# A change to a kernel

A Trainium2 kernel in raw Bass. Each change is traced through the code before it is run; then its result is given, and at the end why.

## The inputs

From the reference program:

~~~python
kernel_name = 'mk_xattn_ffn_d1_seqx_r8_a53ef8'
~~~

The reference program's inputs, by name, type and shape:

~~~text
x: float32 [16, 256, 128]
ctx_1024: float32 [16, 64, 128]
mask_BxS2_ik0: int32 [16, 64]
L0_xattn_Wq: float32 [128, 128]
L0_xattn_Wk: float32 [128, 128]
L0_xattn_Wv: float32 [128, 128]
L0_xattn_Wo: float32 [128, 128]
L0_ffn_gate_w: float32 [8, 128]
L0_ffn_wi_gate: float32 [8, 512, 128]
L0_ffn_wi_up: float32 [8, 512, 128]
L0_ffn_wo: float32 [8, 128, 512]
~~~

## The kernel

This version passes the check below. Parts that the changes do not touch are left out, as marked.

~~~python
from contextlib import ExitStack
import concourse.bass as bass
import numpy as np
from concourse import mybir
F32 = mybir.dt.float32
F32R = mybir.dt.float32r
BF16 = mybir.dt.bfloat16
I32 = mybir.dt.int32
ALU = mybir.AluOpType
ACT = mybir.ActivationFunctionType
AX = mybir.AxisListType
P = 128
B, LQ, LK, D = 16, 256, 64, 128
HEADS, DPH = 16, 8
GROUPS, HG = 4, 4
TOKENS = B * LQ
TILES = TOKENS // P
E, F, TOPK = 8, 512, 2
CAP = int(TOKENS / E * 1.25)
ESLOTS = TOPK * CAP
SLOTS = E * ESLOTS
STILES = ESLOTS // P
ROW = 132
EPS = 1e-5
BIG = float(2.0 ** 127)
SCALE = DPH ** -0.5
ONE_ROW = 96
NROW = ONE_ROW + 1 + HEADS
FT = F // P
CHUNKS = [(0, 4), (4, 3), (7, 3)]
KBUF = 4
VROW = 2 * 144
BLOCKS = [(0, 4), (4, 4), (8, 2), (10, 2), (12, 1), (13, 1), (14, 1), (15, 1)]
ROUTED = {first + n + 2: m for m, (first, n) in enumerate(BLOCKS)}
POINTS = [(0, 1), (2, 3), (4, 5), (6, 7), (8, 9), (10, 11), (), (), (), (12, 13), (14, 15), (16, 17, 18, 19, 20, 21)]
SENDS = {8: 3, 9: 3, 10: 2, 11: 3, 12: 3, 13: 3, 14: 3, 15: 3, 16: 3, 17: 2, 18: 2, 19: 2}
PLACED = 16 * 4 * HG
C_IDENT = 0
C_KMASK = C_IDENT + P
C_VMASK = C_KMASK + GROUPS * HG
C_REV = C_VMASK + 2 * P
C_BASE = C_REV + E
C_LIMIT = C_BASE + TOPK * E
C_TRASH = C_LIMIT + TOPK
C_TOKEN = C_TRASH + TILES * TOPK
C_TRI = C_TOKEN + TILES
NCONST = C_TRI + P
# ... lines 48 to 73 left out
def program(nc, x, ctx, mask, wq, wk, wv, wo, gate, wgu, wdn, const, empty, zeros, out):
    slots = nc.dram_tensor("slots", [SLOTS + TOPK * TOKENS, ROW], F32, kind="Internal").ap()
    x_t = x.rearrange("(t p) d -> p t d", p=P)
    out_t = out[0:TOKENS, :].rearrange("(t p) d -> p t d", p=P)
    with ExitStack() as stack:
        def sb(name, shape, dt=F32, where=stack):
            return where.enter_context(nc.sbuf_tensor(name, shape, dt))
        def sem(name):
            return stack.enter_context(nc.semaphore(name))
        X = sb("X", [P, TILES, D])
        C = sb("C", [P, NCONST])
        W_RAW = [sb(f"w_raw{v}", [P, 2 * F + FT * D]) for v in range(2)]
        W_HI = [sb(f"w_hi{v}", [P, 2 * F], F32R) for v in range(2)]
        W_LO = [sb(f"w_lo{v}", [P, 2 * F], F32R) for v in range(2)]
        XL = [sb(f"xl{v}", [P, STILES, ROW]) for v in range(2)]
        IDX = [sb(f"idx{v}", [P, STILES], I32) for v in range(2)]
        part1 = ExitStack()
        def s1(name, shape, dt=F32):
            return sb(name, shape, dt, part1)
        TRI = s1("tri", [P, P], BF16)
        ONES = s1("ones", [P, P], BF16)
        CTX = s1("ctx", [P, B, LK])
        CTXM = s1("ctxm", [P, B, LK])
        CTX_HI = s1("ctx_hi", [P, B * LK], F32R)
        CTX_LO = s1("ctx_lo", [P, B * LK], F32R)
        MASKI = s1("maski", [P, B, LK], I32)
        MASKF = s1("maskf", [P, B, LK])
        ANY = s1("any", [P, B])
        NW = D + GROUPS * 96
        WQK = s1("wqk", [P, NW])
        WQK_HI = s1("wqk_hi", [P, NW], F32R)
        WQK_LO = s1("wqk_lo", [P, NW], F32R)
        SEL_HI = s1("sel_hi", [P, GROUPS, 3, 32], F32R)
        SEL_LO = s1("sel_lo", [P, GROUPS, 3, 32], F32R)
        WV = s1("wv", [P, D])
        WO = s1("wo", [P, D])
        GATE = s1("gate", [P, E])
        KC = s1("kc", [P, B, GROUPS, LK])
        V2 = s1("v2", [P, B, VROW])
        STATS = s1("stats", [P, TILES, 6])
        MV = s1("mv", [P, TILES, 2])
        VE = s1("ve", [P, TILES])
        RSTD = s1("rstd", [P, TILES])
        HALF = s1("half", [P, TILES])
        XN = [s1(f"xn{v}", [P, 2, D]) for v in range(2)]
        XT_HI = [s1(f"xt_hi{v}", [P, LQ], F32R) for v in range(2)]
        XT_LO = [s1(f"xt_lo{v}", [P, LQ], F32R) for v in range(2)]
        Q_HI = s1("q_hi", [P, LQ], F32R)
        Q_LO = s1("q_lo", [P, LQ], F32R)
        QS = [s1(f"qs{v}", [P, GROUPS, LQ], F32R) for v in range(2)]
        KS = s1("ks", [P, KBUF, GROUPS, HG * LK], F32R)
        MNEG = [s1(f"mneg{v}", [P, 2, 1 + HEADS]) for v in range(2)]
        PROBS = [s1(f"probs{v}", [P, GROUPS, 2, LQ]) for v in range(2)]
        LOGD = s1("logd", [P, LQ])
        GUESS = s1("guess", [P, LQ])
        ERR = s1("err", [P, LQ])
        RNEG = s1("rneg", [P, LQ])
        AT = s1("at", [P, LQ])
# ... lines 132 to 135 left out
        RALL = s1("rall", [P, TILES, ROW])
        X2T = [s1(f"x2t{v}", [P, LQ]) for v in range(2)]
        LOGIT = s1("logit", [P, TILES, E])
# ... lines 139 to 141 left out
        TOP = s1("top", [P, 8, TOPK])
        CODE = s1("code", [P, 8, TOPK])
        OH = s1("oh", [P, 8, TOPK, E], BF16)
        SEEN = s1("seen", [P, TOPK * E], BF16)
        ADDED = s1("added", [P, TOPK * E])
        DELTA = s1("delta", [P, 8])
        EXPD = s1("expd", [P, 8])
        DEN = s1("den", [P, 8])
        LIMIT = s1("limit", [P, 8, TOPK])
        PAST = s1("past", [P, 8, TOPK], I32)
        TRASH = s1("trash", [P, TILES, TOPK], I32)
        SLOT = s1("slot", [P, TILES, TOPK], I32)
        part1.close()
        part2 = ExitStack()
        def s2(name, shape, dt=F32):
            return sb(name, shape, dt, part2)
        EX_HI = [s2(f"ex_hi{v}", [P, ESLOTS], F32R) for v in range(2)]
        EX_LO = [s2(f"ex_lo{v}", [P, ESLOTS], F32R) for v in range(2)]
        SG = [s2(f"sg{v}", [P, 512]) for v in range(2)]
        H = [s2(f"h{v}", [P, FT, 512]) for v in range(2)]
        YS = [s2(f"ys{v}", [P, 4, D]) for v in range(2)]
        part2.close()
        BANK = [stack.enter_context(nc.psum_tensor(f"bank{i}", [P, 512], F32)) for i in range(8)]
        MX, ST, QP, DEN_PS, M0, M1 = BANK[0:2], BANK[2:4], BANK[4], BANK[5], BANK[6], BANK[7]
        OUT_PS = ST[1]
        RANKS = DEN_PS[:, LQ:2 * LQ]
        K_PS = [MX[0], MX[1], QP, DEN_PS]
        GATE_PS, UP_PS, TB, Y_PS = BANK[0:2], BANK[2:4], BANK[4:6], BANK[6:8]
        const_in, mask_in, ctx_in, w_in = sem("const_in"), sem("mask_in"), sem("ctx_in"), sem("w_in")
        x_in = [sem(f"x_in{q}") for q in range(4)]
        ext_in, wqk_in = sem("ext_in"), sem("wqk_in")
        filled = sem("filled")
        raw_in = [sem(f"raw_in{v}") for v in range(2)]
        setup = sem("setup")
# ... lines 176 to 194 left out
        rk_used, slot_ready = sem("rk_used"), sem("slot_ready")
        sent = [sem(f"sent{v}") for v in range(2)]
        xl_in = [sem(f"xl_in{v}") for v in range(2)]
        w_hi_ready, w_ready = sem("w_hi_ready"), sem("w_ready")
        tb_full, ex_hi_ready, ex_ready, idx_ready = sem("tb_full"), sem("ex_hi_ready"), sem("ex_ready"), sem("idx_ready")
        g_full, u_full = sem("g_full"), sem("u_full")
        sg_ready, h_ready, dn_full, y_ready = sem("sg_ready"), sem("h_ready"), sem("dn_full"), sem("y_ready")
        returned = [sem(f"returned{v}") for v in range(2)]
        spare_in, stored = sem("spare_in"), sem("stored")
        IDENT = C[:, C_IDENT:C_IDENT + P]
        KMASK = C[:, C_KMASK:C_VMASK]
        VMASK = C[:, C_VMASK:C_REV].rearrange("p (s g c) -> p s g c", s=2, g=GROUPS)
        def over_batches(eng, step):
            for i in range(-1, B + 4):
                step(0, i)
        def has(it, off, ahead):
            return not isinstance(it, int) or 0 <= off + ahead < B
        def wait(eng, s, value):
            if not isinstance(value, int) or value > 0:
                eng.wait_ge(s, value)
        def held(eng, value):
            return value if isinstance(value, int) else eng.to_reg(value)
        def over_experts(eng, pair):
            pair(0, False)
            with eng.Fori(1, E // 2 - 1) as it:
                pair(it, False)
            pair(E // 2 - 1, True)
        RETURNS = [[sum(CHUNKS[m % 3][1] for m in range(n) if m % 2 == w) for w in range(2)] for n in range(7)]
        block = stack.enter_context(nc.Block())
        @block.sync
        def _(sp):
            sp.dma_start(MASKI[:].rearrange("p b k -> p (b k)"),
                         mask.rearrange("b k -> (b k)").rearrange("(a n) -> a n", a=1).to_broadcast([P, B * LK])
                         ).then_inc(mask_in, 16)
# ... lines 229 to 231 left out
            sp.dma_start(X[:, 0:8, :], x_t[:, 0:8, :]).then_inc(x_in[0], 16)
            sp.dma_start(C[:], const).then_inc(const_in, 16)
            sp.dma_start(WV[:], wv).then_inc(w_in, 16)
            for q in range(1, 4):
# ... lines 236 to 245 left out
            for v in range(2):
                sp.dma_start(W_RAW[v][:, 0:2 * F], wgu[v]).then_inc(raw_in[v], 16)
                sp.dma_start(W_RAW[v][:, 2 * F:], wdn[v]).then_inc(raw_in[v], 16)
            sp.wait_ge(k_used, 8)
            sp.wait_ge(ext_in, 64)
            def place_keys(j):
                b = slice(2 * j, 2 * j + 2)
                to = slice(2 * j % KBUF, 2 * j % KBUF + 2)
                done = keys_in[j % 2]
                sp.wait_ge(st_full, 4 * (2 * j - 2))
                for part in range(4):
                    for h in range(HG):
                        rows = slice(32 * part + DPH * h, 32 * part + DPH * h + DPH) if part < 3 else slice(ONE_ROW, ONE_ROW + 1)
                        sp.dma_start(KS[rows, to, :, h * LK:(h + 1) * LK].bitcast(F32), KC[rows, b, :, :]).then_inc(done, 16)
            def store_sums(i):
                sp.wait_ge(x1_ready, i + 1)
                sp.dma_start(out_t[:, 2 * i:2 * i + 2, :], X[:, 2 * i:2 * i + 2, :]).then_inc(stored, 16)
# ... lines 263 to 273 left out
            def pair(it, last):
                for v in range(2):
                    if last:
                        continue
                    sp.wait_ge(y_ready, 6 * it + 3 * v + 3)
                    e = 2 * it + (v + 2)
                    sp.dma_start(W_RAW[v][:, 0:2 * F], wgu[bass.ds(e, 1)].rearrange("a p f -> (a p) f")).then_inc(raw_in[v], 16)
                    sp.dma_start(W_RAW[v][:, 2 * F:], wdn[bass.ds(e, 1)].rearrange("a p f -> (a p) f")).then_inc(raw_in[v], 16)
                    sp.dma_start(XL[v][:], slots[bass.ds(e * ESLOTS, ESLOTS), :].rearrange("(t p) c -> p t c", p=P)
                                 ).then_inc(xl_in[v], 16)
# ... lines 284 to 289 left out
        def _(pool):
# ... lines 291 to 313 left out
            def inverse_deviation(part, tiles):
                pool.wait_ge(ve_ready, part)
                nc.gpsimd.tensor_tensor(RSTD[:, tiles], VE[:, tiles], HALF[:, tiles], ALU.pow).then_inc(rstd_ready, 1)
            inverse_deviation(1, slice(0, 8))
            pool.wait_ge(const_in, 16)
            pool.wait_ge(k_used, 8)
            pool.wait_ge(ext_in, 64)
            def spread_keys(i):
                nc.gpsimd.tensor_tensor(
                    KS[0:NROW, i].rearrange("p g (h k) -> p g h k", h=HG),
                    KC[0:NROW, i].unsqueeze(2).to_broadcast([NROW, GROUPS, HG, LK]),
                    KMASK[0:NROW].rearrange("p (g h) -> p g h", g=GROUPS).unsqueeze(3).to_broadcast([NROW, GROUPS, HG, LK]),
                    ALU.mult).then_inc(ks_ready, 1)
            def inverse_deviation2(it, off):
                i, u = 2 * it + off, off % 2
                wait(pool, ve2_ready, i - 1)
                nc.gpsimd.tensor_tensor(RSTD2[u][:], VE2[u][:], HALF[:, 0:2], ALU.pow).then_inc(rstd2_ready, 1)
            def send(tile):
                for k in range(TOPK):
                    nc.gpsimd.indirect_dma_start(
                        out=slots[:, :], out_offset=bass.IndirectOffsetOnAxis(ap=SLOT[:, tile, k:k + 1], axis=0),
                        in_=RALL[:, tile, :], in_offset=None).then_inc(sent[k], 16)
            def step(it, off):
                if has(it, off, -2):
# ... lines 338 to 344 left out
                for tile in range(first, first + SENDS.get(off, 0)):
                    if tile == 0:
                        pool.wait_ge(filled, 16 * E)
                    for m, (b0, n) in enumerate(BLOCKS):
                        if tile == 2 * b0:
                            pool.wait_ge(slot_ready, m + 1)
                    send(tile)
            over_batches(pool, step)
            def split_weights(e, v, loads):
                loaded, used = held(pool, 32 * loads), held(pool, 12 * e - 12)
                pool.wait_ge(const_in, 16)
                pool.wait_ge(raw_in[v], loaded)
                wait(pool, u_full, used)
                nc.gpsimd.tensor_copy(W_HI[v][:], W_RAW[v][:, 0:2 * F]).then_inc(w_hi_ready, 1)
                pool.wait_ge(w_hi_ready, e + 1)
                nc.gpsimd.tensor_tensor(W_LO[v][:], W_RAW[v][:, 0:2 * F], W_HI[v][:].bitcast(F32), ALU.subtract
                                        ).then_inc(w_ready, 1)
            def pair(it, last):
                for v in range(2):
                    if not (last and v == 1) and not (isinstance(it, int) and it == 0 and v == 0):
                        split_weights(2 * it + (v + 1), 1 - v, it + (v + 1))
                    for w in range(2):
                        wait(pool, returned[w], 160 * it + 16 * RETURNS[3 * v][w])
                    for c, (t0, nt) in enumerate(CHUNKS):
                        n = 3 * v + c
                        rows = held(pool, 6 * it + (n + 1))
                        pool.wait_ge(stored, 16 * B)
                        pool.wait_ge(y_ready, rows)
                        for t in range(nt):
                            j = t0 + t
                            nc.gpsimd.indirect_dma_start(
                                out=out[:, :],
                                out_offset=bass.IndirectOffsetOnAxis(ap=IDX[v][:, j:j + 1], axis=0),
                                in_=YS[n % 2][:, t, :], in_offset=None, compute_op=ALU.add).then_inc(returned[n % 2], 16)
            pool.wait_ge(spare_in, 16)
            over_experts(pool, pair)
        @block.scalar
        def _(act):
            nc.scalar.preload_act_table_set("natural_log_exp_and_others")
            act.wait_ge(wqk_in, 32)
            nc.scalar.copy(WQK_HI[:], WQK[:]).then_inc(wsplit, 1)
            act.wait_ge(setup, 3)
            nc.scalar.copy(CTX_HI[:], CTXM[:].rearrange("p b k -> p (b k)")).then_inc(ctx_split, 1)
            for n in range(8):
                g, half = n // 2, n % 2
                act.wait_ge(k_full, n + 1)
                nc.scalar.copy(KC[0:96, 8 * half:8 * half + 8, g, :].bitcast(F32R),
                               K_PS[n % 4][0:96, :].rearrange("p (b k) -> p b k", k=LK)).then_inc(k_hi, 1)
            def exps(it, off, c, j):
                i = 2 * it + (off + c)
                act.wait_ge(st_full, 4 * i + (j + 1))
                if j == 0:
                    wait(act, pv_full, i - 1)
                nc.scalar.activation(PROBS[(off + c) % 2][:, j].rearrange("p s q -> p (s q)"), ST[j % 2][:], ACT.Exp
                                     ).then_inc(p_ready, 1)
            def keep_values(n):
                act.wait_ge(v_full, n + 1)
                act.wait_ge(v2_clear, 1)
                for half in range(2):
                    rows = slice(LK * half, LK * half + LK)
                    to = V2[rows, 4 * n:4 * n + 4].rearrange("p b (s x) -> p b s x", s=2)[:, :, :, DPH * half:DPH * half + D]
                    ins = nc.scalar.copy(to.rearrange("p b s (g c) -> p b s g c", g=GROUPS)[:, :, :, :, 0:DPH],
                                         ST[n % 2][rows, :].rearrange("p (b g s f e) -> p b s g f e", b=4, g=GROUPS, s=2, f=2)[:, :, :, :, half, :])
                ins.then_inc(v_used, 1)
            def stack_queries(it, off, h):
                i, u = 2 * it + off, off % 2
                act.wait_ge(sel_full, 2 * i + (3 + h))
                if h == 0:
                    wait(act, st_full, 4 * i)
                nc.scalar.copy(QS[1 - u][0:96, 2 * h:2 * h + 2, :].rearrange("p g q -> p (g q)"), QP[0:96, :]).then_inc(qs_ready, 1)
            def step(it, off):
# ... lines 416 to 428 left out
                if has(it, off, 1):
                    act.wait_ge(q_full, i + 2)
                    nc.scalar.mul(Q_HI[:], M0[:, 0:LQ], SCALE).then_inc(qhi_ready, 1)
                if first:
                    keep_values(2)
                    keep_values(3)
                if has(it, off, -1):
                    act.wait_ge(den_full, i)
                    nc.scalar.activation(LOGD[:], DEN_PS[:, 0:LQ], ACT.Ln).then_inc(logd_ready, 1)
                if has(it, off, -2):
                    act.wait_ge(tx2_full, i - 1)
                    nc.scalar.copy(X2T[u][:], M1[:, 0:LQ]).then_inc(x2t_ready, 1)
                if has(it, off, -1):
                    act.wait_ge(logd_ready, i)
                    nc.scalar.activation(GUESS[:], LOGD[:], ACT.Exp, scale=-1.0).then_inc(guess_ready, 1)
                if has(it, off, 1):
                    stack_queries(it, off, 0)
                if off in ROUTED:
                    tiles = 2 * BLOCKS[ROUTED[off]][1]
                    act.wait_ge(delta_ready, ROUTED[off] + 1)
                    nc.scalar.activation(EXPD[:, 0:tiles], DELTA[:, 0:tiles], ACT.Exp).then_inc(expd_ready, 1)
                if has(it, off, 0):
                    act.wait_ge(mt_full, i + 1)
                    nc.scalar.copy(QS[u][ONE_ROW:NROW, :, :],
                                   M0[0:1 + HEADS, 0:LQ].unsqueeze(1).to_broadcast([1 + HEADS, GROUPS, LQ])).then_inc(aug_ready, 1)
                if has(it, off, 1):
                    stack_queries(it, off, 1)
                if has(it, off, 0):
                    exps(it, off, 0, 0)
                    exps(it, off, 0, 1)
                if off in (B + 1, B + 2):
                    v = off - B - 1
                    act.wait_ge(raw_in[v], 32)
                    nc.scalar.copy(W_HI[v][:], W_RAW[v][:, 0:2 * F]).then_inc(w_hi_ready, 1)
            over_batches(act, step)
            nc.scalar.preload_act_table_set("silu_and_others")
            def slots_hi(tn, v):
                for c, (t0, nt) in enumerate(CHUNKS):
                    act.wait_ge(tb_full, tn + (c + 1))
                    nc.scalar.copy(EX_HI[v][:, t0 * P:(t0 + nt) * P], TB[(3 * v + c) % 2][:, 0:nt * P]).then_inc(ex_hi_ready, 1)
            slots_hi(0, 0)
            def pair(it, last):
                for v in range(2):
                    for c, (t0, nt) in enumerate(CHUNKS):
                        for f in range(FT):
                            m = 12 * v + 4 * c + f
                            act.wait_ge(g_full, 24 * it + (m + 1))
                            wait(act, h_ready, 24 * it + (m - 1))
                            nc.scalar.activation(SG[m % 2][:, 0:nt * P], GATE_PS[m % 2][:, 0:nt * P], ACT.Silu).then_inc(sg_ready, 1)
                    if not (last and v == 1):
                        slots_hi(6 * it + (3 * v + 3), 1 - v)
            over_experts(act, pair)
        @block.tensor
        def _(pe):
            def product3(ps, hi, lo, m_hi, m_lo):
                nc.tensor.matmul(ps, hi, m_hi, start=True, stop=False)
                nc.tensor.matmul(ps, lo, m_hi, start=False, stop=False)
                return nc.tensor.matmul(ps, hi, m_lo, start=False, stop=True)
# ... lines 487 to 497 left out
            def row_scores(it, off, m):
                i, u = 2 * it + off, off % 2
                t, b = m // 2, m % 2
                if m == 0:
# ... lines 502 to 504 left out
                    else:
                        pe.wait_ge(keys_in[i // 2 % 2], PLACED * (i // 4))
                wait(pe, m_ready, 4 * i + (m - 1))
                for gg in range(2):
                    g = 2 * b + gg
                    mm = nc.tensor.matmul(MX[b][:, gg * HG * LK:(gg + 1) * HG * LK],
                                          QS[u][0:ONE_ROW + 1, g, t * P:(t + 1) * P], KS[0:ONE_ROW + 1, i % KBUF, g, :],
                                          start=True, stop=True)
                mm.then_inc(mx_full, 1)
            def scores(it, off, c, j):
                i, u = 2 * it + (off + c), (off + c) % 2
                if j == 0:
                    pe.wait_ge(aug_ready, i + 1)
                wait(pe, p_ready, 4 * i + (j - 1))
                if isinstance(it, int) and i == 0 and j < 2:
                    pe.wait_ge(v_used, 4)
                for s in range(2):
                    mm = nc.tensor.matmul(ST[j % 2][:, s * LQ:(s + 1) * LQ], KS[0:NROW, i % KBUF, j, s * P:(s + 1) * P],
                                          QS[u][0:NROW, j, :], start=True, stop=True)
                mm.then_inc(st_full, 1)
            def select(it, off, h):
                i = 2 * it + off
                if h == 0:
                    pe.wait_ge(qlo_ready, i + 2)
                wait(pe, qs_ready, 2 * i + (2 + h))
                for gg in range(2):
                    g = 2 * h + gg
                    ps = QP[0:96, gg * LQ:(gg + 1) * LQ]
                    nc.tensor.matmul(ps, SEL_HI[:, g].rearrange("p a c -> p (a c)"), Q_HI[:], start=True, stop=False)
                    mm = nc.tensor.matmul(ps, SEL_LO[:, g].rearrange("p a c -> p (a c)"), Q_LO[:], start=False, stop=True)
                mm.then_inc(sel_full, 1)
            def project_values(n):
                pe.wait_ge(w_in, 48)
                if n >= 2:
                    pe.wait_ge(v_used, n - 1)
                for b in range(4):
                    for copy in range(2):
                        mm = nc.tensor.matmul(ST[n % 2][copy * LK:(copy + 1) * LK, b * D:(b + 1) * D], CTX[:, 4 * n + b, :], WV[:],
                                              start=True, stop=True)
                mm.then_inc(v_full, 1)
            def values(it, off, what):
                i, v = off, (off + 1) % 2
                for s in range(2):
                    for g in range(GROUPS):
                        w = V2[:, i - 1, s * D + 32 * g:s * D + 32 * g + 32] if what == 0 else VMASK[:, s, g, :]
                        mm = nc.tensor.matmul((OUT_PS, DEN_PS)[what][32 * g:32 * g + 32, 0:LQ], w,
                                              PROBS[v][:, g, s, :], start=(s == 0), stop=(s == 1))
                return mm
            def rank(m):
                tiles, n = 2 * BLOCKS[m][1], TOPK * E
                pe.wait_ge(oh_ready, m + 1)
                wait(pe, rk_used, m)
                ranks = RANKS[:, 0:tiles * n]
                oh = OH[:, 0:tiles].rearrange("p t k e -> p t (k e)")
                nc.tensor.matmul(ranks, TRI[:], oh.rearrange("p t n -> p (t n)"), start=True, stop=False, skip_group_check=True)
                for t in range(tiles - 1):
                    nc.tensor.matmul(ranks[:, (t + 1) * n:], ONES[:], oh[:, t:t + 1, :].to_broadcast([P, tiles - 1 - t, n]),
                                     start=False, stop=False, skip_group_check=True)
                nc.tensor.matmul(ranks, ONES[:], SEEN[:].unsqueeze(1).to_broadcast([P, tiles, n]),
                                 start=False, stop=True, skip_group_check=True).then_inc(rk_full, 1)
            def step(it, off):
# ... lines 566 to 611 left out
                if has(it, off, 0):
                    pe.wait_ge(m_ready, 4 * i + 4)
                    for t in range(2):
                        mm = nc.tensor.transpose(M0[0:1 + HEADS, t * P:(t + 1) * P], MNEG[u][:, t, :], IDENT)
                    mm.then_inc(mt_full, 1)
                if has(it, off, -2):
                    pe.wait_ge(x2t_ready, i - 1)
                    for t in range(2):
                        mm = nc.tensor.matmul(M1[:, t * E:(t + 1) * E], X2T[u][:, t * P:(t + 1) * P], GATE[:], start=True, stop=True)
                    mm.then_inc(lg_full, 1)
                if has(it, off, 1):
                    select(it, off, 1)
                if has(it, off, -1):
# ... lines 625 to 627 left out
                    for t in range(2):
                        mm = nc.tensor.matmul(M1[:, t * D:(t + 1) * D], AT[:, t * P:(t + 1) * P], WO[:], start=True, stop=True)
                    mm.then_inc(wo_full, 1)
                if off in ROUTED:
                    rank(ROUTED[off])
# ... lines 633 to 635 left out
            over_batches(pe, step)
            def turn_slots(tn, loads, v, chunks):
                pe.wait_ge(xl_in[v], 16 * loads)
                for c in chunks:
                    t0, nt = CHUNKS[c]
                    wait(pe, ex_ready, tn + (c - 1))
                    for t in range(nt):
                        mm = nc.tensor.transpose(TB[(3 * v + c) % 2][:, t * P:(t + 1) * P], XL[v][:, t0 + t, 0:D], IDENT)
                    mm.then_inc(tb_full, 1)
            def down(it, n, v, nt):
                pe.wait_ge(h_ready, 24 * it + 4 * (n + 1))
                if n >= 2 or not isinstance(it, int):
                    wait(pe, y_ready, 6 * it + (n - 1))
                for t in range(nt):
                    for f in range(FT):
                        mm = nc.tensor.matmul(Y_PS[n % 2][:, t * D:(t + 1) * D], H[n % 2][:, f, t * P:(t + 1) * P],
                                              W_RAW[v][:, 2 * F + f * D:2 * F + (f + 1) * D], start=(f == 0), stop=(f == FT - 1))
                mm.then_inc(dn_full, 1)
            turn_slots(0, 1, 0, (0, 1, 2))
            def pair(it, last):
                for v in range(2):
                    pe.wait_ge(w_ready, 2 * it + (v + 1))
                    for c, (t0, nt) in enumerate(CHUNKS):
                        n = 3 * v + c
                        pe.wait_ge(ex_ready, 6 * it + (n + 1))
                        cols = slice(t0 * P, (t0 + nt) * P)
                        for f in range(FT):
                            m = 4 * n + f
                            for ps, w0, read, full in ((GATE_PS, 0, sg_ready, g_full), (UP_PS, F, h_ready, u_full)):
                                wait(pe, read, 24 * it + (m - 1))
                                w = slice(w0 + f * P, w0 + (f + 1) * P)
                                mm = product3(ps[m % 2][:, 0:nt * P], W_HI[v][:, w], W_LO[v][:, w], EX_HI[v][:, cols], EX_LO[v][:, cols])
                                mm.then_inc(full, 1)
                            if f == 1 and c > 0:
                                down(it, n - 1, v, CHUNKS[c - 1][1])
                    if not (last and v == 1):
                        turn_slots(6 * it + (3 * v + 3), it + (v + 1), 1 - v, (0, 1))
                    down(it, 3 * v + 2, v, CHUNKS[2][1])
                    if not (last and v == 1):
                        turn_slots(6 * it + (3 * v + 3), it + (v + 1), 1 - v, (2,))
            over_experts(pe, pair)
        @block.vector
        def _(dve):
            dve.wait_ge(mask_in, 16)
            nc.vector.tensor_copy(MASKF[:], MASKI[:]).then_inc(setup, 1)
            dve.wait_ge(setup, 1)
            nc.vector.tensor_reduce(ANY[:], MASKF[:], AX.X, ALU.max).then_inc(setup, 1)
            dve.wait_ge(setup, 2)
            dve.wait_ge(ctx_in, 16)
            any_b = ANY[:].unsqueeze(2).to_broadcast([P, B, LK])
            nc.vector.tensor_tensor(CTXM[:], CTX[:], any_b, ALU.mult).then_inc(setup, 1)
            dve.wait_ge(wsplit, 1)
            nc.vector.tensor_tensor(WQK_LO[:], WQK[:], WQK_HI[:].bitcast(F32), ALU.subtract).then_inc(wsplit, 1)
            dve.wait_ge(ctx_split, 1)
            nc.vector.tensor_tensor(CTX_LO[:], CTXM[:].rearrange("p b k -> p (b k)"), CTX_HI[:].bitcast(F32), ALU.subtract
                                    ).then_inc(ctx_split, 1)
            nc.vector.tensor_scalar(MASKF[:], MASKF[:], -1.0, BIG, ALU.add, ALU.mult).then_inc(setup, 1)
            dve.wait_ge(setup, 4)
            nc.vector.tensor_tensor(MASKF[:], MASKF[:], any_b, ALU.mult).then_inc(setup, 1)
            def statistics(first, last):
                for t in range(first, last):
                    if t % 8 == 0:
                        dve.wait_ge(x_in[t // 8], 16)
                    ins = nc.vector.bn_stats(STATS[:, t, :], X[:, t, :])
                return ins
            def mean_and_variance(first, last, steps):
                dve.wait_ge(setup, steps)
                for t in range(first, last):
                    ins = nc.vector.bn_aggr(MV[:, t, :], STATS[:, t, :])
                ins.then_inc(setup, 1)
                dve.wait_ge(setup, steps + 1)
                nc.vector.tensor_scalar(VE[:, first:last], MV[:, first:last, 1], EPS, None, ALU.add).then_inc(ve_ready, 1)
            statistics(0, 8).then_inc(setup, 1)
            mean_and_variance(0, 8, 6)
# ... lines 710 to 715 left out
            def norm(i, v):
                dve.wait_ge(rstd_ready, i // 4 + 1 if isinstance(i, int) else 4)
                wait(dve, tx_full, i - 1)
                xv, mv, rstd = X[:, bass.ds(2 * i, 2), :], MV[:, bass.ds(2 * i, 2), :], RSTD[:, bass.ds(2 * i, 2)]
                for t in range(2):
                    ins = nc.vector.tensor_scalar(XN[v][:, t, :], xv[:, t, :], mv[:, t, 0:1], rstd[:, t:t + 1], ALU.subtract, ALU.mult)
                ins.then_inc(xn_ready, 1)
            norm(0, 0)
            def row_max(it, off, m):
                i, u = 2 * it + off, off % 2
                t, b = m // 2, m % 2
                dve.wait_ge(mx_full, 4 * i + (m + 1))
                if m == 0:
                    wait(dve, mt_full, i - 1)
                nc.vector.tensor_reduce(MNEG[u][:, t, 1 + 8 * b:9 + 8 * b], MX[b][:].rearrange("p (h k) -> p h k", k=LK),
                                        AX.X, ALU.max, negate=True).then_inc(m_ready, 1)
            def link(m, done):
                dve.wait_ge(route_step, ROUTE * m + done)
# ... lines 734 to 753 left out
            ROUTE = 16
# ... lines 755 to 770 left out
            def place(m, part):
# ... lines 772 to 786 left out
                elif part == 4:
                    dve.wait_ge(rk_full, m + 1)
                    nc.vector.tensor_tensor(R3[:, 0:tiles], RANKS[:, 0:tiles * TOPK * E].rearrange("p (t n) -> p t n", t=tiles),
                                            OH[:, 0:tiles].rearrange("p t k e -> p t (k e)"), ALU.mult).then_inc(rk_used, 1)
                elif part == 5:
                    link(m, 13)
# ... lines 793 to 806 left out
            def routing(i, point):
                if i not in ROUTED:
                    return
                for part in POINTS[point]:
                    if part < 12:
                        choose(ROUTED[i], part)
                    else:
                        place(ROUTED[i], part - 12)
            def step(it, off):
                i, u = 2 * it + off, off % 2
                if off == B + 3:
                    for v in range(2):
                        dve.wait_ge(w_hi_ready, v + 1)
                        nc.vector.tensor_tensor(W_LO[v][:], W_RAW[v][:, 0:2 * F], W_HI[v][:].bitcast(F32), ALU.subtract).then_inc(w_ready, 1)
                if has(it, off, 0):
                    row_max(it, off, 0)
                if has(it, off, -2):
                    there = held(dve, 2 * i - 3)
                    dve.wait_ge(x_in[3], 16)
                    dve.wait_ge(ln2_step, there)
                    for t in range(2):
                        ins = nc.vector.bn_aggr(MV2[u][:, t, :], STATS2[u][:, t, :])
                    ins.then_inc(ln2_step, 1)
                if has(it, off, 1):
                    dve.wait_ge(xth_ready, i + 2)
                    nc.vector.tensor_tensor(XT_LO[1 - u][:], M0[:, 0:LQ], XT_HI[1 - u][:].bitcast(F32), ALU.subtract).then_inc(xtl_ready, 1)
                routing(i, 0)
                if has(it, off, -2):
                    dve.wait_ge(ln2_step, 2 * i - 2)
                    nc.vector.tensor_scalar(VE2[u][:], MV2[u][:, :, 1], EPS, None, ALU.add).then_inc(ve2_ready, 1)
                routing(i, 1)
                if has(it, off, 0):
                    row_max(it, off, 1)
                routing(i, 2)
                if has(it, off, 1):
                    dve.wait_ge(qhi_ready, i + 2)
                    wait(dve, sel_full, 2 * i + 2)
                    nc.vector.scalar_tensor_tensor(out=Q_LO[:], in0=M0[:, 0:LQ], scalar=SCALE, in1=Q_HI[:].bitcast(F32),
                                                   op0=ALU.mult, op1=ALU.subtract).then_inc(qlo_ready, 1)
                routing(i, 3)
                if has(it, off, -2):
# ... lines 848 to 887 left out
                if has(it, off, -1):
# ... lines 889 to 891 left out
                    for t in range(2):
                        ins = nc.vector.bn_stats(STATS2[1 - u][:, t, :], xv[:, t, :])
                    ins.then_inc(ln2_step, 1)
                routing(i, 11)
                if isinstance(it, int) and -1 <= off < 2:
# ... lines 897 to 900 left out
            def slots_lo(tn, v):
                for c, (t0, nt) in enumerate(CHUNKS):
                    cols = slice(t0 * P, (t0 + nt) * P)
                    dve.wait_ge(ex_hi_ready, tn + (c + 1))
                    nc.vector.tensor_tensor(EX_LO[v][:, cols], TB[(3 * v + c) % 2][:, 0:nt * P], EX_HI[v][:, cols].bitcast(F32),
                                            ALU.subtract).then_inc(ex_ready, 1)
            def tokens_of(v, loads):
                dve.wait_ge(xl_in[v], 16 * loads)
                nc.vector.tensor_copy(IDX[v][:], XL[v][:, :, D + 2]).then_inc(idx_ready, 1)
            def weigh(it, n, v):
                t0, nt = CHUNKS[n % 3]
                dve.wait_ge(dn_full, 6 * it + (n + 1))
                wait(dve, returned[n % 2], 160 * it + 16 * RETURNS[n][n % 2])
                for t in range(nt):
                    k = (t0 + t) * P // CAP
                    ins = nc.vector.tensor_scalar(YS[n % 2][:, t, :], Y_PS[n % 2][:, t * D:(t + 1) * D],
                                                  XL[v][:, t0 + t, D + k:D + k + 1], None, ALU.mult)
                ins.then_inc(y_ready, 1)
            slots_lo(0, 0)
            tokens_of(0, 1)
            def pair(it, last):
                for v in range(2):
                    for c, (t0, nt) in enumerate(CHUNKS):
                        n = 3 * v + c
                        for f in range(FT):
                            m = 4 * n + f
                            dve.wait_ge(sg_ready, 24 * it + (m + 1))
                            dve.wait_ge(u_full, 24 * it + (m + 1))
                            if f == 0:
                                wait(dve, dn_full, 6 * it + (n - 1))
                            nc.vector.tensor_tensor(H[n % 2][:, f, 0:nt * P], SG[m % 2][:, 0:nt * P], UP_PS[m % 2][:, 0:nt * P],
                                                    ALU.mult).then_inc(h_ready, 1)
                            if f == 2 and c > 0:
                                weigh(it, n - 1, v)
                    if not (last and v == 1):
                        slots_lo(6 * it + (3 * v + 3), 1 - v)
                    weigh(it, 3 * v + 2, v)
                    if not (last and v == 1):
                        for w in range(2):
                            wait(dve, returned[w], 160 * it + 16 * RETURNS[3 * v][w])
                        tokens_of(1 - v, it + (v + 1))
            over_experts(dve, pair)
def kernel(**inputs):
    import concourse.bacc as bacc
# ... lines 945 to 947 left out
    def stacked(w):
        g = w.reshape(D, GROUPS, 1, 32)
        return np.ascontiguousarray(np.broadcast_to(g, (D, GROUPS, 3, 32)).reshape(D, GROUPS * 96))
# ... lines 951 to 967 left out
    args = [nc.dram_tensor(f"in_{n}", v.shape, mybir.dt.from_np(v.dtype), kind="ExternalInput").ap() for n, v in arrays.items()]
    args.append(nc.dram_tensor("out", (TOKENS + ESLOTS, D), F32, kind="ExternalOutput").ap())
# ... lines 970 to 973 left out
~~~

## The check

Each version is built for the chip and then run in the instruction-level simulator with its race detector on. The run must end, and the outputs must be finite and agree with the reference within bounds. A version can fail by a data race, a semaphore race, a deadlock, NaN or inf, wrong values, a read of memory that it has not written, or a refusal by the build. The simulator fills memory that was never written with NaN and refuses most reads of bytes that still belong to an earlier tile. The race detector takes semaphore waits and drains, with what follows from them, as order. Queue order serves between TensorE's matmuls and transposes, except in the row-tile case below; on another engine it does not order a compute instruction's write after an earlier compute instruction's read, whatever the distance. It also counts as data races, when nothing orders them, two engines on one PSUM bank and 32-partition quadrant, reads included; two matmuls from different row tiles of one tiling mode into one bank and quadrant; and two Pool instructions in which different Q7 cores both read or both write the same 16 partitions, the cores being counted from each operand's start partition. A wait on an engine's compute instruction covers its earlier compute instructions. Most reads of SBUF or PSUM bytes last written under another tensor's name are refused, padding included.

## Change 1, to the kernel above

~~~diff
--- before.py
+++ after.py
@@ -28,6 +28,7 @@
 NROW = ONE_ROW + 1 + HEADS
 FT = F // P
 CHUNKS = [(0, 4), (4, 3), (7, 3)]
+WCOLS = 2 * F + FT * D
 KBUF = 4
 VROW = 2 * 144
 BLOCKS = [(0, 4), (4, 4), (8, 2), (10, 2), (12, 1), (13, 1), (14, 1), (15, 1)]
@@ -82,21 +83,23 @@
             return stack.enter_context(nc.semaphore(name))
         X = sb("X", [P, TILES, D])
         C = sb("C", [P, NCONST])
-        W_RAW = [sb(f"w_raw{v}", [P, 2 * F + FT * D]) for v in range(2)]
-        W_HI = [sb(f"w_hi{v}", [P, 2 * F], F32R) for v in range(2)]
-        W_LO = [sb(f"w_lo{v}", [P, 2 * F], F32R) for v in range(2)]
+        W_RAW = [sb(f"w_raw{v}", [P, WCOLS]) for v in range(2)]
+        W_HI = [sb(f"w_hi{v}", [P, WCOLS], F32R) for v in range(2)]
+        IDX = [sb(f"idx{v}", [P, STILES], I32) for v in range(2)]
+        part0 = ExitStack()
+        CTXM = sb("ctxm", [P, B, LK], F32, part0)
+        CTX_HI = sb("ctx_hi", [P, B * LK], F32R, part0)
+        CTX_LO = sb("ctx_lo", [P, B * LK], F32R, part0)
+        MASKI = sb("maski", [P, B, LK], I32, part0)
+        part0.close()
+        W_LO = [sb(f"w_lo{v}", [P, WCOLS], F32R) for v in range(2)]
         XL = [sb(f"xl{v}", [P, STILES, ROW]) for v in range(2)]
-        IDX = [sb(f"idx{v}", [P, STILES], I32) for v in range(2)]
         part1 = ExitStack()
         def s1(name, shape, dt=F32):
             return sb(name, shape, dt, part1)
         TRI = s1("tri", [P, P], BF16)
         ONES = s1("ones", [P, P], BF16)
         CTX = s1("ctx", [P, B, LK])
-        CTXM = s1("ctxm", [P, B, LK])
-        CTX_HI = s1("ctx_hi", [P, B * LK], F32R)
-        CTX_LO = s1("ctx_lo", [P, B * LK], F32R)
-        MASKI = s1("maski", [P, B, LK], I32)
         MASKF = s1("maskf", [P, B, LK])
         ANY = s1("any", [P, B])
         NW = D + GROUPS * 96
@@ -158,7 +161,10 @@
         EX_HI = [s2(f"ex_hi{v}", [P, ESLOTS], F32R) for v in range(2)]
         EX_LO = [s2(f"ex_lo{v}", [P, ESLOTS], F32R) for v in range(2)]
         SG = [s2(f"sg{v}", [P, 512]) for v in range(2)]
-        H = [s2(f"h{v}", [P, FT, 512]) for v in range(2)]
+        H = [s2(f"h{v}", [P, 512]) for v in range(2)]
+        H_HI = [s2(f"h_hi{v}", [P, FT, 512], F32R) for v in range(2)]
+        H_LO = [s2(f"h_lo{v}", [P, FT, 512], F32R) for v in range(2)]
+        YT = s2("yt", [P, 512])
         YS = [s2(f"ys{v}", [P, 4, D]) for v in range(2)]
         part2.close()
         BANK = [stack.enter_context(nc.psum_tensor(f"bank{i}", [P, 512], F32)) for i in range(8)]
@@ -166,7 +172,7 @@
         OUT_PS = ST[1]
         RANKS = DEN_PS[:, LQ:2 * LQ]
         K_PS = [MX[0], MX[1], QP, DEN_PS]
-        GATE_PS, UP_PS, TB, Y_PS = BANK[0:2], BANK[2:4], BANK[4:6], BANK[6:8]
+        GATE_PS, UP_PS, TB, YT_PS, Y_PS = BANK[0:2], BANK[2:4], BANK[4:6], BANK[6], BANK[7]
         const_in, mask_in, ctx_in, w_in = sem("const_in"), sem("mask_in"), sem("ctx_in"), sem("w_in")
         x_in = [sem(f"x_in{q}") for q in range(4)]
         ext_in, wqk_in = sem("ext_in"), sem("wqk_in")
@@ -198,7 +204,8 @@
         w_hi_ready, w_ready = sem("w_hi_ready"), sem("w_ready")
         tb_full, ex_hi_ready, ex_ready, idx_ready = sem("tb_full"), sem("ex_hi_ready"), sem("ex_ready"), sem("idx_ready")
         g_full, u_full = sem("g_full"), sem("u_full")
-        sg_ready, h_ready, dn_full, y_ready = sem("sg_ready"), sem("h_ready"), sem("dn_full"), sem("y_ready")
+        sg_ready, h_ready, hh_ready, hl_ready = sem("sg_ready"), sem("h_ready"), sem("hh_ready"), sem("hl_ready")
+        dn_full, yt_ready, y_full, y_ready = sem("dn_full"), sem("yt_ready"), sem("y_full"), sem("y_ready")
         returned = [sem(f"returned{v}") for v in range(2)]
         spare_in, stored = sem("spare_in"), sem("stored")
         IDENT = C[:, C_IDENT:C_IDENT + P]
@@ -219,6 +226,8 @@
             with eng.Fori(1, E // 2 - 1) as it:
                 pair(it, False)
             pair(E // 2 - 1, True)
+        def scattered(it, n):
+            return 160 * it + 16 * (RETURNS[n][n % 2] if n >= 0 else RETURNS[5][1] - 10)
         RETURNS = [[sum(CHUNKS[m % 3][1] for m in range(n) if m % 2 == w) for w in range(2)] for n in range(7)]
         block = stack.enter_context(nc.Block())
         @block.sync
@@ -350,19 +359,8 @@
                             pool.wait_ge(slot_ready, m + 1)
                     send(tile)
             over_batches(pool, step)
-            def split_weights(e, v, loads):
-                loaded, used = held(pool, 32 * loads), held(pool, 12 * e - 12)
-                pool.wait_ge(const_in, 16)
-                pool.wait_ge(raw_in[v], loaded)
-                wait(pool, u_full, used)
-                nc.gpsimd.tensor_copy(W_HI[v][:], W_RAW[v][:, 0:2 * F]).then_inc(w_hi_ready, 1)
-                pool.wait_ge(w_hi_ready, e + 1)
-                nc.gpsimd.tensor_tensor(W_LO[v][:], W_RAW[v][:, 0:2 * F], W_HI[v][:].bitcast(F32), ALU.subtract
-                                        ).then_inc(w_ready, 1)
             def pair(it, last):
                 for v in range(2):
-                    if not (last and v == 1) and not (isinstance(it, int) and it == 0 and v == 0):
-                        split_weights(2 * it + (v + 1), 1 - v, it + (v + 1))
                     for w in range(2):
                         wait(pool, returned[w], 160 * it + 16 * RETURNS[3 * v][w])
                     for c, (t0, nt) in enumerate(CHUNKS):
@@ -459,7 +457,7 @@
                 if off in (B + 1, B + 2):
                     v = off - B - 1
                     act.wait_ge(raw_in[v], 32)
-                    nc.scalar.copy(W_HI[v][:], W_RAW[v][:, 0:2 * F]).then_inc(w_hi_ready, 1)
+                    nc.scalar.copy(W_HI[v][:], W_RAW[v][:]).then_inc(w_hi_ready, 1)
             over_batches(act, step)
             nc.scalar.preload_act_table_set("silu_and_others")
             def slots_hi(tn, v):
@@ -467,16 +465,55 @@
                     act.wait_ge(tb_full, tn + (c + 1))
                     nc.scalar.copy(EX_HI[v][:, t0 * P:(t0 + nt) * P], TB[(3 * v + c) % 2][:, 0:nt * P]).then_inc(ex_hi_ready, 1)
             slots_hi(0, 0)
+            def round_products(it, n, f, nt):
+                m = 4 * n + f
+                act.wait_ge(h_ready, 24 * it + (m + 1))
+                if f == 0:
+                    wait(act, dn_full, 6 * it + (n - 1))
+                nc.scalar.copy(H_HI[n % 2][:, f, 0:nt * P], H[m % 2][:, 0:nt * P]).then_inc(hh_ready, 1)
+            def keep_products(it, n):
+                nt = CHUNKS[n % 3][1]
+                act.wait_ge(dn_full, 6 * it + (n + 1))
+                wait(act, y_full, 6 * it + n)
+                nc.scalar.copy(YT[:, 0:nt * P], YT_PS[:, 0:nt * P]).then_inc(yt_ready, 1)
+            def weigh(it, n):
+                t0, nt = CHUNKS[n % 3]
+                v = n // 3 % 2
+                act.wait_ge(y_full, 6 * it + (n + 1))
+                wait(act, returned[n % 2], scattered(it, n))
+                for t in range(nt):
+                    k = (t0 + t) * P // CAP
+                    ins = nc.scalar.activation(YS[n % 2][:, t, :], Y_PS[:, t * D:(t + 1) * D], ACT.Copy,
+                                               scale=XL[v][:, t0 + t, D + k:D + k + 1])
+                ins.then_inc(y_ready, 1)
+            def round_weights(it, v):
+                act.wait_ge(raw_in[1 - v], 32 * it + 32 * (v + 1))
+                wait(act, dn_full, 6 * it + 3 * v)
+                nc.scalar.copy(W_HI[1 - v][:], W_RAW[1 - v][:]).then_inc(w_hi_ready, 1)
             def pair(it, last):
                 for v in range(2):
                     for c, (t0, nt) in enumerate(CHUNKS):
+                        n = 3 * v + c
+                        started = not (isinstance(it, int) and it == 0 and n == 0)
                         for f in range(FT):
-                            m = 12 * v + 4 * c + f
+                            m = 4 * n + f
+                            if f == 2 and started:
+                                keep_products(it, n - 1)
                             act.wait_ge(g_full, 24 * it + (m + 1))
                             wait(act, h_ready, 24 * it + (m - 1))
                             nc.scalar.activation(SG[m % 2][:, 0:nt * P], GATE_PS[m % 2][:, 0:nt * P], ACT.Silu).then_inc(sg_ready, 1)
+                            if f > 0:
+                                round_products(it, n, f - 1, nt)
+                        round_products(it, n, FT - 1, nt)
+                        if started:
+                            weigh(it, n - 1)
+                        if c == 0 and not (last and v == 1) and not (isinstance(it, int) and it == 0 and v == 0):
+                            round_weights(it, v)
                     if not (last and v == 1):
                         slots_hi(6 * it + (3 * v + 3), 1 - v)
+                if last:
+                    keep_products(it, 5)
+                    weigh(it, 5)
             over_experts(act, pair)
         @block.tensor
         def _(pe):
@@ -642,21 +679,30 @@
                     for t in range(nt):
                         mm = nc.tensor.transpose(TB[(3 * v + c) % 2][:, t * P:(t + 1) * P], XL[v][:, t0 + t, 0:D], IDENT)
                     mm.then_inc(tb_full, 1)
-            def down(it, n, v, nt):
-                pe.wait_ge(h_ready, 24 * it + 4 * (n + 1))
-                if n >= 2 or not isinstance(it, int):
-                    wait(pe, y_ready, 6 * it + (n - 1))
-                for t in range(nt):
-                    for f in range(FT):
-                        mm = nc.tensor.matmul(Y_PS[n % 2][:, t * D:(t + 1) * D], H[n % 2][:, f, t * P:(t + 1) * P],
-                                              W_RAW[v][:, 2 * F + f * D:2 * F + (f + 1) * D], start=(f == 0), stop=(f == FT - 1))
+            def down(it, n):
+                v, nt = n // 3 % 2, CHUNKS[n % 3][1]
+                pe.wait_ge(hl_ready, 24 * it + 4 * (n + 1))
+                wait(pe, yt_ready, 6 * it + n)
+                for f in range(FT):
+                    w = slice(2 * F + f * D, 2 * F + (f + 1) * D)
+                    ps, hi, lo = YT_PS[:, 0:nt * P], H_HI[n % 2][:, f, 0:nt * P], H_LO[n % 2][:, f, 0:nt * P]
+                    nc.tensor.matmul(ps, W_HI[v][:, w], hi, start=(f == 0), stop=False)
+                    nc.tensor.matmul(ps, W_LO[v][:, w], hi, start=False, stop=False)
+                    mm = nc.tensor.matmul(ps, W_HI[v][:, w], lo, start=False, stop=(f == FT - 1))
                 mm.then_inc(dn_full, 1)
+            def turn_back(it, n):
+                pe.wait_ge(yt_ready, 6 * it + (n + 1))
+                wait(pe, y_ready, 6 * it + n)
+                for t in range(CHUNKS[n % 3][1]):
+                    mm = nc.tensor.transpose(Y_PS[:, t * D:(t + 1) * D], YT[:, t * P:(t + 1) * P], IDENT)
+                mm.then_inc(y_full, 1)
             turn_slots(0, 1, 0, (0, 1, 2))
             def pair(it, last):
                 for v in range(2):
                     pe.wait_ge(w_ready, 2 * it + (v + 1))
                     for c, (t0, nt) in enumerate(CHUNKS):
                         n = 3 * v + c
+                        started = not (isinstance(it, int) and it == 0 and n == 0)
                         pe.wait_ge(ex_ready, 6 * it + (n + 1))
                         cols = slice(t0 * P, (t0 + nt) * P)
                         for f in range(FT):
@@ -666,13 +712,15 @@
                                 w = slice(w0 + f * P, w0 + (f + 1) * P)
                                 mm = product3(ps[m % 2][:, 0:nt * P], W_HI[v][:, w], W_LO[v][:, w], EX_HI[v][:, cols], EX_LO[v][:, cols])
                                 mm.then_inc(full, 1)
-                            if f == 1 and c > 0:
-                                down(it, n - 1, v, CHUNKS[c - 1][1])
+                            if f == 1 and started:
+                                down(it, n - 1)
+                            if f == 2 and started:
+                                turn_back(it, n - 1)
                     if not (last and v == 1):
-                        turn_slots(6 * it + (3 * v + 3), it + (v + 1), 1 - v, (0, 1))
-                    down(it, 3 * v + 2, v, CHUNKS[2][1])
-                    if not (last and v == 1):
-                        turn_slots(6 * it + (3 * v + 3), it + (v + 1), 1 - v, (2,))
+                        turn_slots(6 * it + (3 * v + 3), it + (v + 1), 1 - v, (0, 1, 2))
+                if last:
+                    down(it, 5)
+                    turn_back(it, 5)
             over_experts(pe, pair)
         @block.vector
         def _(dve):
@@ -817,7 +865,7 @@
                 if off == B + 3:
                     for v in range(2):
                         dve.wait_ge(w_hi_ready, v + 1)
-                        nc.vector.tensor_tensor(W_LO[v][:], W_RAW[v][:, 0:2 * F], W_HI[v][:].bitcast(F32), ALU.subtract).then_inc(w_ready, 1)
+                        nc.vector.tensor_tensor(W_LO[v][:], W_RAW[v][:], W_HI[v][:].bitcast(F32), ALU.subtract).then_inc(w_ready, 1)
                 if has(it, off, 0):
                     row_max(it, off, 0)
                 if has(it, off, -2):
@@ -907,17 +955,16 @@
             def tokens_of(v, loads):
                 dve.wait_ge(xl_in[v], 16 * loads)
                 nc.vector.tensor_copy(IDX[v][:], XL[v][:, :, D + 2]).then_inc(idx_ready, 1)
-            def weigh(it, n, v):
-                t0, nt = CHUNKS[n % 3]
-                dve.wait_ge(dn_full, 6 * it + (n + 1))
-                wait(dve, returned[n % 2], 160 * it + 16 * RETURNS[n][n % 2])
-                for t in range(nt):
-                    k = (t0 + t) * P // CAP
-                    ins = nc.vector.tensor_scalar(YS[n % 2][:, t, :], Y_PS[n % 2][:, t * D:(t + 1) * D],
-                                                  XL[v][:, t0 + t, D + k:D + k + 1], None, ALU.mult)
-                ins.then_inc(y_ready, 1)
             slots_lo(0, 0)
             tokens_of(0, 1)
+            def rest_of_products(it, n, f, nt):
+                m = 4 * n + f
+                dve.wait_ge(hh_ready, 24 * it + (m + 1))
+                nc.vector.tensor_tensor(H_LO[n % 2][:, f, 0:nt * P], H[m % 2][:, 0:nt * P], H_HI[n % 2][:, f, 0:nt * P].bitcast(F32),
+                                        ALU.subtract).then_inc(hl_ready, 1)
+            def rest_of_weights(it, v):
+                dve.wait_ge(w_hi_ready, 2 * it + (v + 2))
+                nc.vector.tensor_tensor(W_LO[1 - v][:], W_RAW[1 - v][:], W_HI[1 - v][:].bitcast(F32), ALU.subtract).then_inc(w_ready, 1)
             def pair(it, last):
                 for v in range(2):
                     for c, (t0, nt) in enumerate(CHUNKS):
@@ -926,16 +973,16 @@
                             m = 4 * n + f
                             dve.wait_ge(sg_ready, 24 * it + (m + 1))
                             dve.wait_ge(u_full, 24 * it + (m + 1))
-                            if f == 0:
-                                wait(dve, dn_full, 6 * it + (n - 1))
-                            nc.vector.tensor_tensor(H[n % 2][:, f, 0:nt * P], SG[m % 2][:, 0:nt * P], UP_PS[m % 2][:, 0:nt * P],
+                            wait(dve, hl_ready, 24 * it + (m - 1))
+                            nc.vector.tensor_tensor(H[m % 2][:, 0:nt * P], SG[m % 2][:, 0:nt * P], UP_PS[m % 2][:, 0:nt * P],
                                                     ALU.mult).then_inc(h_ready, 1)
-                            if f == 2 and c > 0:
-                                weigh(it, n - 1, v)
+                            if f > 0:
+                                rest_of_products(it, n, f - 1, nt)
+                        rest_of_products(it, n, FT - 1, nt)
+                        if c == 0 and not (last and v == 1) and not (isinstance(it, int) and it == 0 and v == 0):
+                            rest_of_weights(it, v)
                     if not (last and v == 1):
                         slots_lo(6 * it + (3 * v + 3), 1 - v)
-                    weigh(it, 3 * v + 2, v)
-                    if not (last and v == 1):
                         for w in range(2):
                             wait(dve, returned[w], 160 * it + 16 * RETURNS[3 * v][w])
                         tokens_of(1 - v, it + (v + 1))
~~~

### Trace

1. Hunks in order.
 - Constants: adds `WCOLS` = 1536.
 - Allocation: `W_RAW`, `W_HI`, `W_LO` become `WCOLS` wide. `IDX` moves up. `CTXM`, `CTX_HI`, `CTX_LO`, `MASKI` go into `part0`, closed before `W_LO` and `XL`.
 - Part 2: `H` becomes two [P,512] buffers. `H_HI`, `H_LO`, `YT` are new. `YT_PS` is bank 6 and `Y_PS` bank 7.
 - Semaphores: `hh_ready`, `hl_ready`, `yt_ready`, `y_full`. Helper: `scattered`.
 - Pool: `split_weights` removed.
 - ACT: wider `W_HI` copy, plus `round_products`, `keep_products`, `weigh`, `round_weights`.
 - PE: new `down` and `turn_back`, each one chunk late.
 - DVE: wider `W_LO`, `weigh` removed, `rest_of_products` and `rest_of_weights` added.

2. Space. CAP is 640, ESLOTS 1280, STILES 10. Persistent growth is 4096 B each for `W_HI` and `W_LO`, +8192. The four `part0` tensors leave part 1, −16384. They lie under `W_LO` (12288 B) and `XL` (10560 B), which cover them. Part 2 is 10240+10240+4096+4096+16384+16384+2048+4096 = 67584 B, under a part 1 of more than 129000 B. The peak falls by 8192 B.

3. Does `part0` sharing lose live data? `MASKI` is read once, by `MASKF`'s copy. `CTXM`, `CTX_HI`, `CTX_LO` serve the splits and, as far as printed, the early key projection. `W_LO` is first written at `off == B + 3`, the last step, after DVE has waited on many later PE counts. `XL` receives slot rows, which need the finished routing. The initial `XL` load lines are left out and are not guessed at. Nothing printed touches these names late.

4. Does the longer part 2 reach `RALL`, still read by sends? The printed tensors before `RALL` total about 109800 B, above 67584. The newly covered range holds `V2`, `XT`, `Q` and part of `QS`, dead once the first slots are loaded and turned.

5. H pipeline, chunk n, m = 4n+f. DVE writes `H[m % 2]` after `hl_ready` ≥ m−1. Rest m−2 was issued one f earlier, and it waited on `hh_ready` m−1, so both readers are finished. ACT rounds f−1 after silu f. DVE takes the rest f−1 after H f. At m=2: `hl_ready` 1 comes from rest 0, issued after H 1, which needs only silu 1 and `u_full` 2. No cycle.

6. `H_HI[n % 2]` reuse: `if f == 0: wait(act, dn_full, 6 * it + (n - 1))`. For n=2 this is 1, raised by down(0) in PE chunk 1. `H_LO` follows through `hh_ready`. `down` waits `hl_ready` 24it+4(n+1), which carries DVE's wait on ACT, so both operands are covered.

7. Down-projection order. PE in chunk 1: products f=0,1, then down(0) with `hl_ready` 4 and `yt_ready` 0, products f=2, then turn_back(0) with `yt_ready` 1 and `y_ready` 0. ACT in chunk 1: silu 0, silu 1, round 0, keep_products(0) on `dn_full` 1, silu 2. PE's f=2 products need only silu 0 and H 0 of that chunk. Then weigh(0) waits `y_full` 1. No engine waits for something queued behind itself.

8. Seam, it=1, n=0: down(1,−1) has v = −1//3%2 = 1, nt 3, parity 1, `hl_ready` 24, `yt_ready` 5. keep gives `dn_full` 6 and `y_full` 5. weigh waits `y_full` 6. `scattered(1,-1)` = 160+16(7−10) = 112 = 16·7, chunks 1 and 3 of iteration 0. Correct. Last: down(3,5) waits `hl_ready` 96 and `yt_ready` 23; ACT then keeps on `dn_full` 24 and weighs on `scattered(3,5)` = 592, where 480+112 agrees. Pool's last wait, `y_ready` 24, is met.

9. Banks. `down` writes bank 6 after `yt_ready` for the previous chunk; only ACT reads it. Bank 7 is transposed into after `y_ready`; only ACT reads it. The first part writing clears bits once at f=0, and the 12 products accumulate over the same columns, as the Trainium skill's PSUM page asks of one group. `YT` is rewritten after `y_full`. The shape is W[F rows, D]ᵀ·H = [D, slots], turned back per 128 slots: values agree with the old product.

10. Weights. round_weights(0,1) waits `raw_in[0]` 64 and `dn_full` 3. Could that starve? Sync reloads on `y_ready` 3, raised by weigh(2), which ACT issues just before. Closed by that order. `dn_full` 3 is down(2), the last reader of expert 0's `W_HI` and `W_LO`. DVE waits `w_hi_ready` 3 and raises `w_ready` 3; PE wants 3 for expert 2. For it=1, v=0: `raw_in[1]` 64, `dn_full` 6, `w_hi_ready` 4. Expert 7 is rounded at it=3, v=0. Counts match the skips.

11. `W_RAW` overwrite: its readers are now the ACT copy and DVE subtraction, passed to PE by `w_ready` and on to `y_ready`. Reload is ordered.

12. `y_ready` moved from DVE to ACT. Does Pool still see `IDX`? tokens_of precedes that expert's H work on DVE, and `hl_ready`, `dn_full`, `yt_ready`, `y_full`, `y_ready` carry it. The sync reload of `XL[v]` is covered the same way. `IDX[1-v]` is rewritten after `returned` counts for all earlier experts, whose last chunk is weighed in this expert's chunk 0.

13. `YS` reuse: weigh(2) waits `returned[0]` 64, the four scatters of chunk 0. Pool issues chunk 2's scatters only after that weigh, so the count cannot be met by other increments.

14. Turning slots: all three chunks now precede the delayed down. The third waits `ex_ready` tn+1, which needs ACT `slots_hi` and DVE `slots_lo` of chunk 0. ACT arrives after weigh(3v+1), whose turn_back is before turn_slots in PE order. No cycle. `TB` parity is unchanged.

15. Operands. ACT Copy with a [P,1] fp32 scale from SBUF and PSUM input matches the per-partition scale of the Trainium skill's ScalarE page; copy functions are in every table set, so the silu set serves. The `F32R` operands pair with `F32R`. Pool loses work only; its removed `const_in` wait protected no remaining Pool read in that loop.

16. Weighing: every new buffer has a matching count at the first trip, the seam and the end. The riskiest access is the one-chunk-late read of `W_HI[1]` and `W_LO[1]` by down(it,−1) against round_weights(it,0), closed by `wait(act, dn_full, 6 * it + 3 * v)`. The residue is in unprinted lines. The forecast is a pass.

Verdict before the run: it passes the check (chance of passing: 86 in 100).

### Result

The version passed the check. It also gave the right result on a Trainium2 chip.

## Why change 1 passed

A near version failed with a data race:

~~~text
RaceCondition: Single-core race (core 0)
WRITE(ctx) without proper synchronization with prior op WRITE(maski) that updates mask_in to 16, but this WRITE only waited on mask_in >= 0. Both are SDMA packets (numbered per (queue, engine) ring, over the whole run, in the order their producers registered them): prior is packets on HWDGE queue of SP (qSPDynamicHW) engines 0,1,2,3,4,5,6,7,8,9,10,11,12,13,14,15 (#0 on engine 0); current is packets on HWDGE queue of SP (qSPDynamicHW) engines 0,1,2,3,4,5,6,7,8,9,10,11,12,13,14,15 (#1 on engine 0): same ring (engine 0), but no packet from #0 up to (not including) #1 carries DMB or WB, and a bit  [cut]
[cut]
~~~

From that version to this one:

~~~diff
--- before.py
+++ after.py
@@ -86,5 +86,4 @@
         W_RAW = [sb(f"w_raw{v}", [P, WCOLS]) for v in range(2)]
         W_HI = [sb(f"w_hi{v}", [P, WCOLS], F32R) for v in range(2)]
-        XL = [sb(f"xl{v}", [P, STILES, ROW]) for v in range(2)]
         IDX = [sb(f"idx{v}", [P, STILES], I32) for v in range(2)]
         part0 = ExitStack()
@@ -95,4 +94,5 @@
         part0.close()
         W_LO = [sb(f"w_lo{v}", [P, WCOLS], F32R) for v in range(2)]
+        XL = [sb(f"xl{v}", [P, STILES, ROW]) for v in range(2)]
         part1 = ExitStack()
         def s1(name, shape, dt=F32):
@@ -362,4 +362,6 @@
             def pair(it, last):
                 for v in range(2):
+                    for w in range(2):
+                        wait(pool, returned[w], 160 * it + 16 * RETURNS[3 * v][w])
                     for c, (t0, nt) in enumerate(CHUNKS):
                         n = 3 * v + c
~~~

The easiest place to break is the space of the closed `part0`. Its tensors occupy, from its start, `CTXM` 0 to 4096, `CTX_HI` to 8192, `CTX_LO` to 12288 and `MASKI` 12288 to 16384 bytes per partition. The two `W_LO` buffers after `part0.close()` take only 2·6144 = 12288. What keeps it right is `XL = [sb(f"xl{v}", [P, STILES, ROW]) for v in range(2)]` standing after `W_LO`: 2·5280 = 10560 more, so part 1 starts at 22848, past `MASKI`.

The near version declared `XL` before `part0`. Part 1 then started at 12288, and after `TRI` and `ONES` (512 bytes) `CTX` took 12800 to 16896, over `MASKI`. The message names that pair: WRITE(ctx) against WRITE(maski), with `mask_in` waited only to 0. Both are DMAs on the SP queue.

The deciding rule is in the message and in the Trainium skill's DMA page: the same ring does not order two DMA writes; the completion semaphore does. The added `returned` waits on Pool are not what this message concerns. The near version on a chip: not run.

The trace in hindsight. The forecast was right. Step 2 decided it: `W_LO` 12288 plus `XL` 10560 gives 22848, against 16384 for `part0`, so no part 1 tensor falls on `MASKI`. The trace used this as a cover check and never asked which early DMA would land there otherwise; step 16 ranked a weight read as riskiest instead. The recounted 67584, 112, 592 and 96 agree with the code. Step 3 left the first `XL` load and the key projection to unprinted lines, and step 4 rested partly on them; the pass settles both for the checker.

To carry over. When early tensors are closed so that later ones reuse their bytes, lay out the offsets and check that no tensor loaded by an early DMA falls on one whose own load may still be in flight, even on the same queue.
